# A change to a kernel

A Trainium2 kernel in Tile for eight cores. Each change is traced through the code before it is run; then its result is given, and at the end why.

## The inputs

From the reference program:

~~~python
kernel_name = 'mk_seq_preln_d1_jaxref_r8_37118f'
~~~

The reference program's inputs, by name, type and shape, before any split over the cores:

~~~text
L0_attn_x: bfloat16 [8, 512, 128]
L0_attn_w_q: bfloat16 [128, 1024]
L0_attn_w_kv: bfloat16 [128, 2048]
L0_attn_w_out: bfloat16 [1024, 128]
L0_attn_b_out: bfloat16 [128]
L0_attn_sort_w: bfloat16 [1, 12, 128, 64]
L0_ffn_attn_nw: bfloat16 [128]
L0_ffn_attn_nb: bfloat16 [128]
L0_ffn_wg: bfloat16 [128, 8]
L0_ffn_inter_w: bfloat16 [8, 128, 512]
L0_ffn_inter_b: bfloat16 [8, 512]
L0_ffn_output_w: bfloat16 [8, 512, 128]
L0_ffn_output_b: bfloat16 [8, 128]
L0_ffn_res_inter_w: bfloat16 [128, 512]
L0_ffn_res_inter_b: bfloat16 [512]
L0_ffn_res_output_w: bfloat16 [512, 128]
L0_ffn_res_output_b: bfloat16 [128]
L0_ffn_res_coef: bfloat16 [128, 2]
~~~

## The kernel

This version passes the check below.

~~~python
import numpy as np
import ml_dtypes
from concourse import bass, mybir
DT = mybir.dt
ACT = mybir.ActivationFunctionType
ALU = mybir.AluOpType
AX = mybir.AxisListType
ENG = mybir.EngineType
NEG = -30000.0
def input_shard_spec():
    return {"L0_attn_x": (("core_a", "core_b", "hbm"), None, None)}
def _consts():
    p = np.arange(128)
    ident = np.eye(128, dtype=np.float32)
    c = np.arange(64)
    u = (p % 32) // 8
    mask_s = np.where(((c[None, :] % 32) // 8) == u[:, None], 0.0, NEG)
    cb = c // 8
    d = cb[None, :] - u[:, None]
    mid = (d >= 0) & (d <= 2) & (c[None, :] < 48)
    first = mid & ~((p[:, None] < 32) & (c[None, :] < 8))
    last = mid & ~((p[:, None] >= 96) & (c[None, :] >= 40))
    ml = [np.where(m, 0.0, NEG) for m in (first, mid, last)]
    tri = (p[:, None] < p[None, :]).astype(np.float32)
    bf = ml_dtypes.bfloat16
    c1 = np.concatenate([ident.astype(bf).view(np.uint16), ident.astype(np.float16).view(np.uint16)], axis=1).view(bf)
    b16 = np.concatenate([-ident, mask_s] + ml + [tri, np.ones((128, 128)), -np.ones((128, 128))], axis=1).astype(bf)
    sel = np.zeros((128, 8, 128), np.float32)
    for e in range(8):
        sel[32 * (e % 4) + e, e, :] = 1.0
    bind = (p[:, None] // 8 == np.arange(16)[None, :]).astype(np.float32)
    rev = np.broadcast_to(8.0 - np.arange(8), (128, 8))
    f32 = np.concatenate([bind, rev, -np.ones((128, 128)), ident], axis=1)
    before = (np.arange(8)[None, :] < np.arange(8)[:, None]).astype(np.float32)
    return c1, b16, sel.reshape(128, 1024).astype(bf), f32.astype(np.float32), before.astype(np.float32)
def kernel(tc, ins, outs):
    nc = tc.nc
    F32, F16, BF = DT.float32, DT.float16, DT.bfloat16
    out = outs[0]
    c1_np, b16_np, sel_np, f32_np, before_np = _consts()
    c1_d = nc.inline_tensor(c1_np, name="c_c1")
    b16_d = nc.inline_tensor(b16_np, name="c_b16")
    sel_d = nc.inline_tensor(sel_np, name="c_sel")
    f32_d = nc.inline_tensor(f32_np, name="c_f32")
    bef_d = nc.inline_tensor(before_np, name="c_bef")
    pid = nc.sync.partition_id()
    with (
        tc.sbuf_pool(name="w", bufs=1) as W,
        tc.sbuf_pool(name="k", bufs=3) as K3,
        tc.psum_pool(name="ps", bufs=4) as PS,
        tc.psum_pool(name="pq", bufs=2) as PQ,
        tc.manual_schedule(engines={ENG.PE, ENG.Activation, ENG.DVE}),
    ):
        mm, act, V = nc.tensor.matmul, nc.scalar.activation, nc.vector
        def psum(shape=(128, 512), dtype=F32):
            return PS.tile(list(shape), dtype, tag="ps", name="ps")
        def pair():
            return PQ.tile([128, 2, 512], F32, tag="pq", name="pq")
        zz = W.tile([128, 512], BF, name="zz")
        V.memset(zz[:], 0.0)
        def warm(dst, n):
            for _ in range(n):
                mm(dst, zz[:, 0:128], zz[:, 0:dst.shape[1]], start=True, stop=True, skip_group_check=True)
        warm(pair()[:, 0], 8)
        x_sb = W.tile([128, 4, 128], BF, name="x_sb")
        nc.sync.dma_start(x_sb[:], ins["L0_attn_x"][0].rearrange("(t p) d -> p t d", p=128))
        c1 = W.tile([128, 256], BF, name="c1")
        nc.scalar.dma_start(c1[:], c1_d[:, :])
        wq = W.tile([128, 1024], BF, name="wq")
        nc.sync.dma_start(wq[:], ins["L0_attn_w_q"][:, :])
        wk = W.tile([128, 1024], BF, name="wk")
        nc.scalar.dma_start(wk[:], ins["L0_attn_w_kv"][:, 0:1024])
        cf = W.tile([128, f32_np.shape[1]], F32, name="cf")
        nc.sync.dma_start(cf[:], f32_d[:, :])
        nc.scalar.preload_act_table_set("natural_log_exp_and_others")
        sw = W.tile([128, 2, 6, 64], BF, name="sw")
        sw_src = ins["L0_attn_sort_w"][0].rearrange("(q h) (s e) v -> h e s q v", h=2, s=2)
        for s in range(2):
            for h2 in range(2):
                nc.sync.dma_start(sw[h2 * 64:(h2 + 1) * 64, s], sw_src[h2, :, s])
        cb = W.tile([128, b16_np.shape[1]], BF, name="cb")
        nc.sync.dma_start(cb[:], b16_d[:, :])
        wv = W.tile([128, 1024], BF, name="wv")
        nc.sync.dma_start(wv[:], ins["L0_attn_w_kv"][:, 1024:2048])
        wo = W.tile([128, 8, 128], BF, name="wo")
        nc.sync.dma_start(wo[:], ins["L0_attn_w_out"].rearrange("(c p) d -> p c d", p=128))
        wgb = W.tile([128, 10], BF, name="wgb")
        nwb = W.tile([128, 2], BF, name="nwb")
        rbi = W.tile([128, 4], BF, name="rbi")
        bob = W.tile([128, 128], BF, name="bob")
        x32 = W.tile([128, 4, 128], F32, name="x32")
        epsb = W.tile([128, 2], F32, name="epsb")
        nc.gpsimd.memset(epsb[:, 0:1], 1e-5)
        nc.gpsimd.memset(epsb[:, 1:2], 1e-17)
        nc.gpsimd.tensor_copy(x32[:], x_sb[:])
        nc.gpsimd.dma_start(bob[:], ins["L0_attn_b_out"][:].partition_broadcast(128))
        nc.gpsimd.dma_start(wgb[:, 0:8], ins["L0_ffn_wg"][:, :])
        nc.gpsimd.dma_start(wgb[:, 8:10], ins["L0_ffn_res_coef"][:, :])
        nc.gpsimd.dma_start(nwb[:, 0:1], ins["L0_ffn_attn_nw"][:].unsqueeze(1))
        nc.gpsimd.dma_start(nwb[:, 1:2], ins["L0_ffn_attn_nb"][:].unsqueeze(1))
        nc.gpsimd.dma_start(rbi[:], ins["L0_ffn_res_inter_b"].rearrange("(c p) -> p c", p=128))
        bef = W.tile([1, 8], F32, name="bef")
        nc.sync.dma_start(bef[:], bef_d[bass.ds(pid, 1), :])
        wr1 = W.tile([128, 512], BF, name="wr1")
        nc.sync.dma_start(wr1[:], ins["L0_ffn_res_inter_w"][:, :])
        selt = W.tile([128, 8, 128], BF, name="selt")
        nc.sync.dma_start(selt[:], sel_d[:, :].rearrange("p (e m) -> p e m", e=8))
        w1 = W.tile([128, 8, 512], BF, name="w1")
        nc.sync.dma_start(w1[:], ins["L0_ffn_inter_w"].rearrange("e m i -> m e i"))
        b1 = W.tile([128, 512], BF, name="b1")
        b2 = W.tile([128, 128], BF, name="b2")
        w2 = W.tile([128, 4, 8, 128], BF, name="w2")
        w2_src = ins["L0_ffn_output_w"].rearrange("e (c p) d -> p c e d", p=128)
        for c in range(4):
            nc.sync.dma_start(w2[:, c], w2_src[:, c])
        wr2 = W.tile([128, 4, 128], BF, name="wr2")
        nc.sync.dma_start(wr2[:], ins["L0_ffn_res_output_w"].rearrange("(c p) d -> p c d", p=128))
        ident = c1[:, 0:128]
        i16 = c1[:, 128:256].bitcast(F16)
        negid = cb[:, 0:128]
        mask_s = cb[:, 128:192]
        mask_l = [cb[:, 192 + 64 * i:256 + 64 * i] for i in range(3)]
        tri = cb[:, 384:512]
        ones16 = cb[:, 512:640]
        neg16 = cb[:, 640:768]
        bind = cf[:, 0:16]
        rev = cf[:, 16:24]
        neg1 = cf[:, 24:152]
        id32 = cf[:, 152:280]
        XA = W.tile([128, 13312], F16, name="XA")
        xnT = XA[:, 0:544]
        nc.gpsimd.memset(xnT[:, 0:8], 0.0)
        nc.gpsimd.memset(xnT[:, 520:544], 0.0)
        nc.gpsimd.memset(b1[:], 0.0)
        nc.gpsimd.memset(b2[:], 0.0)
        nc.sync.dma_start(b1[0:8], ins["L0_ffn_inter_b"][:, :])
        nc.sync.dma_start(b2[0:8], ins["L0_ffn_output_b"][:, :])
        nc.sync.dma_start(b2[8:9], ins["L0_ffn_res_output_b"][:].unsqueeze(0))
        fT = W.tile([128, 512], BF, name="fT")
        nc.gpsimd.memset(fT[:], 0.0)
        ohb = W.tile([128, 4, 128], BF, name="ohb")
        nc.gpsimd.memset(ohb[:], 0.0)
        nwf = W.tile([128, 2], F32, name="nwf")
        nc.gpsimd.tensor_copy(nwf[:], nwb[:])
        wg32 = W.tile([128, 10], F32, name="wg32")
        nc.gpsimd.tensor_copy(wg32[:], wgb[:])
        rbf = W.tile([128, 4], F32, name="rbf")
        nc.gpsimd.tensor_copy(rbf[:], rbi[:])
        xb32 = W.tile([128, 4, 128], F32, name="xb32")
        nc.gpsimd.tensor_tensor(xb32[:], x32[:], bob[:].unsqueeze(1).broadcast_to([128, 4, 128]), ALU.add)
        st = W.tile([128, 4, 6], F32, name="st")
        mv = W.tile([128, 4, 2], F32, name="mv")
        lnv = W.tile([128, 4], F32, name="lnv")
        rs = W.tile([128, 4], F32, name="rs")
        mr = W.tile([128, 4], F32, name="mr")
        rm2 = W.tile([128, 2, 4], F32, name="rm2")
        rhl = W.tile([128, 2, 2, 4], BF, name="rhl")
        brs = W.tile([128, 4, 4, 16], BF, name="brs")
        xn16 = W.tile([128, 4, 128], F16, name="xn16")
        for t in range(4):
            V.bn_stats(st[:, t], x_sb[:, t])
        for t in range(4):
            V.bn_aggr(mv[:, t], st[:, t])
        act(lnv[:], mv[:, :, 1], ACT.Ln, bias=epsb[:, 0:1])
        act(rs[:], lnv[:], ACT.Exp, scale=-0.5)
        V.tensor_tensor(rm2[:, 1], mv[:, :, 0], rs[:], ALU.mult)
        V.tensor_scalar(xn16[:, 0], x_sb[:, 0], mv[:, 0, 0:1], rs[:, 0:1], ALU.subtract, ALU.mult)
        V.tensor_copy(rm2[:, 0], rs[:])
        V.tensor_scalar(xn16[:, 1], x_sb[:, 1], mv[:, 1, 0:1], rs[:, 1:2], ALU.subtract, ALU.mult)
        V.tensor_copy(rhl[:, 0], rm2[:])
        V.tensor_scalar(xn16[:, 2], x_sb[:, 2], mv[:, 2, 0:1], rs[:, 2:3], ALU.subtract, ALU.mult)
        V.tensor_tensor(rhl[:, 1], rm2[:], rhl[:, 0], ALU.subtract)
        V.tensor_scalar(xn16[:, 3], x_sb[:, 3], mv[:, 3, 0:1], rs[:, 3:4], ALU.subtract, ALU.mult)
        V.tensor_tensor(brs[:], bind.unsqueeze(1).unsqueeze(1).broadcast_to([128, 4, 4, 16]),
                        rhl[:].rearrange("p a k t -> p (a k) t").unsqueeze(3).broadcast_to([128, 4, 4, 16]), ALU.mult)
        wqT = W.tile([128, 8, 128], BF, name="wqT")
        wkT = W.tile([128, 8, 128], BF, name="wkT")
        ptq = psum((128, 8, 128), BF)
        for j in range(8):
            nc.tensor.transpose(ptq[:, j], wq[:, j * 128:(j + 1) * 128], ident)
        nc.scalar.copy(wqT[:], ptq[:])
        ptk = psum((128, 8, 128), BF)
        for j in range(8):
            nc.tensor.transpose(ptk[:, j], wk[:, j * 128:(j + 1) * 128], ident)
        V.tensor_copy(wkT[:], ptk[:])
        ptx = psum((128, 512), F16)
        for t in range(4):
            nc.tensor.transpose(ptx[:, t * 128:(t + 1) * 128], xn16[:, t], i16)
        V.tensor_copy(xnT[:, 8:520], ptx[:])
        xTp = W.tile([128, 8, 64], F16, name="xTp")
        nc.scalar.copy(xTp[:], ptx[:].rearrange("p (v t) -> p t v", t=8))
        xbT = W.tile([128, 64], F32, name="xbT")
        pxb = psum()
        for hl in range(2):
            for t in range(4):
                mm(pxb[:, t * 16:(t + 1) * 16], x_sb[:, t], brs[:, 2 * hl, t], start=(hl == 0 and t == 0), stop=False, skip_group_check=True)
        for hl in range(2):
            mm(pxb[:, 0:64], neg16, brs[:, 2 * hl + 1].rearrange("p t b -> p (t b)"), start=False, stop=(hl == 1), skip_group_check=True)
        V.tensor_copy(xbT[:], pxb[:, 0:64])
        B32 = W.tile([128, 2, 6, 64], F32, name="B32")
        pb = [psum(), psum()]
        for q in range(6):
            for side, wT in ((0, wqT), (1, wkT)):
                for h2 in range(2):
                    rows = slice(h2 * 64, h2 * 64 + 64)
                    mm(pb[h2][:, q * 64:(q + 1) * 64], wT[rows, q + 2], sw[rows, side, q], start=(side == 0), stop=(side == 1), skip_group_check=True, tile_position=(h2 * 64, 0))
        for h2 in range(2):
            (V.tensor_copy if h2 else nc.scalar.copy)(B32[:, h2], pb[h2][:, 0:384].rearrange("p (q v) -> p q v", q=6))
        A = W.tile([128, 16, 128], F16, name="A")
        Aq = A[:, :].rearrange("p (q h) d -> p q h d", h=2)
        def emit_A(g, evs, mid=None):
            pa = [psum(), psum()]
            for j in range(4):
                for h2 in range(2):
                    rows = slice(h2 * 64, h2 * 64 + 64)
                    mm(pa[h2][:, j * 128:(j + 1) * 128], wqT[rows, 4 * g + j], wkT[rows, 4 * g + j], start=True, stop=True,
                       skip_group_check=True, tile_position=(h2 * 64, 0))
            for h2 in range(2):
                if h2 and mid:
                    mid()
                evs[h2](Aq[:, 4 * g:4 * g + 4, h2], pa[h2][:].rearrange("p (j d) -> p j d", j=4))
        emit_A(0, (nc.scalar.copy, nc.scalar.copy))
        xnP = W.tile([128, 4, 128], F16, name="xnP")
        ptp = psum((128, 4, 128), F16)
        for m in range(4):
            nc.tensor.transpose(ptp[:, m], xTp[:, 2 * m:2 * m + 2].rearrange("p t v -> p (t v)"), i16)
        nc.scalar.copy(xnP[:], ptp[:])
        pr = psum()
        for h2 in range(2):
            mm(pr[h2 * 64:h2 * 64 + 64, 0:384], xbT[:], B32[:, h2].rearrange("p q v -> p (q v)"), start=True, stop=True)
        prv = pr[:, 0:384].rearrange("p (q v) -> p q v", q=6)
        rm = [W.tile([128, 3], F32, name=f"rm{k}") for k in range(2)]
        rx = [W.tile([128, 3, 64], F32, name=f"rx{k}") for k in range(2)]
        rr = [W.tile([128, 3], F32, name=f"rr{k}") for k in range(2)]
        R16 = [W.tile([128, 3, 64], F16, name=f"R16{k}") for k in range(2)]
        RT = [W.tile([128, 3, 128], F16, name=f"RT{k}") for k in range(2)]
        G = W.tile([128, 16, 512], F16, name="G")
        def emit_G(k, on_v):
            pg = pair()
            for j in range(2):
                mm(pg[:, j], A[:, 2 * k + j], xnT[:, 8:520], start=True, stop=True)
            sc = 1.0 if k < 2 else 0.125
            if on_v:
                V.tensor_scalar(G[:, 2 * k:2 * k + 2], pg[:], sc, None, ALU.mult)
            else:
                act(G[:, 2 * k:2 * k + 2], pg[:], ACT.Copy, scale=sc)
        Xv = XA[:, 544:544 + 6144].rearrange("p (h u t) -> p t h u", h=12, t=8)
        def emit_Xr(half, m):
            px = [psum(), psum()]
            for t2 in range(2):
                rows = slice(t2 * 64, t2 * 64 + 64)
                mm(px[t2][:, 0:384], xnP[rows, m], RT[half][rows].rearrange("p q u -> p (q u)"), start=True, stop=True, tile_position=(t2 * 64, 0))
            for t2 in range(2):
                (V.tensor_copy if t2 else nc.scalar.copy)(Xv[:, 2 * m + t2, half * 6:half * 6 + 6], px[t2][:, 0:384].rearrange("p (h u) -> p h u", h=6))
        def emit_RT(k):
            ptr = psum((128, 3, 128), F16)
            for q in range(3):
                for t2 in range(2):
                    nc.tensor.transpose(ptr[t2 * 64:t2 * 64 + 64, q], R16[k][:, q], i16)
            V.tensor_copy(RT[k][:], ptr[:])
        XT = W.tile([128, 4, 12, 128], F16, name="XT")
        def emit_XT(t):
            for k in range(2):
                pt = psum((128, 6, 128), F16)
                for j in range(6):
                    o = 544 + (6 * k + j) * 512 + t * 128
                    nc.tensor.transpose(pt[:, j], XA[:, o:o + 128], i16)
                (V.tensor_copy if k and t else nc.scalar.copy)(XT[:, t, 6 * k:6 * k + 6], pt[:])
        xs = W.tile([128, 2, 4, 128], F16, name="xs")
        def emit_xs():
            for s in range(2):
                pt = psum((128, 4, 128), F16)
                for t in range(4):
                    o = 32 * s + t * 128
                    nc.tensor.transpose(pt[:, t], xnT[:, o:o + 128], i16)
                V.tensor_copy(xs[:, s], pt[:])
        wvT = W.tile([128, 8, 128], BF, name="wvT")
        VO = W.tile([128, 16, 128], F16, name="VO")
        VOq = VO[:, :].rearrange("p (q h) d -> p q h d", h=2)
        def emit_wvT():
            pt = psum((128, 8, 128), BF)
            for j in range(8):
                nc.tensor.transpose(pt[:, j], wv[:, j * 128:(j + 1) * 128], ident)
            V.tensor_copy(wvT[:], pt[:])
        def emit_VO(g):
            pa = psum()
            h2, lo = g % 2, (g // 2) * 4
            rows = slice(h2 * 64, h2 * 64 + 64)
            for j in range(4):
                mm(pa[:, j * 128:(j + 1) * 128], wvT[rows, lo + j], wo[rows, lo + j], start=True, stop=True, skip_group_check=True)
            act(VOq[:, lo:lo + 4, h2], pa[:].rearrange("p (j d) -> p j d", j=4), ACT.Copy, scale=64.0)
        emit_A(1, (nc.scalar.copy, nc.scalar.copy))
        H2 = (0, 1)
        pk = [prv[:, 3 * k:3 * k + 3] for k in H2]
        for k in H2:
            V.tensor_reduce(rm[k][:], pk[k], AX.X, ALU.max)
        for k in H2:
            V.tensor_scalar(rm[k][:], rm[k][:], 0.0, None, ALU.max)
        for k in H2:
            V.scalar_tensor_tensor(rx[k][:], pk[k], 0.0, rm[k][:].unsqueeze(2).broadcast_to([128, 3, 64]), ALU.max, ALU.subtract)
        for k in H2:
            act(rx[k][:], rx[k][:], ACT.Exp)
        for k in H2:
            V.tensor_reduce(rr[k][:], rx[k][:], AX.X, ALU.add)
        for k in H2:
            V.reciprocal(rr[k][:], rr[k][:])
        for k in H2:
            V.tensor_tensor(R16[k][:], rx[k][:], rr[k][:].unsqueeze(2).broadcast_to([128, 3, 64]), ALU.mult)
        emit_G(0, False)
        emit_G(1, False)
        emit_RT(0)
        emit_RT(1)
        emit_Xr(0, 0)
        emit_Xr(0, 1)
        emit_G(2, False)
        emit_Xr(0, 2)
        emit_Xr(0, 3)
        emit_G(3, True)
        emit_G(4, False)
        x1 = W.tile([128, 4, 128], F32, name="x1")
        psv, Ps, PTs, mxs, o16s, oTs = {}, {}, {}, {}, {}, {}
        pov = {}
        GRP = ((0, 6), (6, 11), (11, 16))
        def emit_S(i):
            t, half = divmod(i, 2)
            ps = psum()
            pv = ps[:].rearrange("p (h j) -> p h j", h=8)
            psv[i] = pv
            if half == 0:
                ml = mask_l[0 if t == 0 else 2 if t == 3 else 1]
                mm(pv[:, 0:4], ident, ml.unsqueeze(1).broadcast_to([128, 4, 64]), start=True, stop=False, skip_group_check=True)
                mm(pv[:, 4:8], ident, mask_s.unsqueeze(1).broadcast_to([128, 4, 64]), start=False, stop=False, skip_group_check=True)
            else:
                mm(pv, ident, mask_s.unsqueeze(1).broadcast_to([128, 8, 64]), start=True, stop=False, skip_group_check=True)
            for hh in range(8):
                h = half * 8 + hh
                for b in range(4):
                    rows = slice(b * 32, b * 32 + 32)
                    tok = t * 128 + b * 32
                    gl = G[:, h, tok:tok + 32]
                    if h < 4:
                        mm(pv[rows, hh, 0:48], gl, xnT[:, tok:tok + 48], start=False, stop=False, skip_group_check=True)
                    else:
                        d = 536 + (h - 4) * 512
                        keys = XA[:, 8 + tok:8 + tok + 2 * d].rearrange("p (s c) -> p s c", s=2)[:, :, 0:32]
                        mm(pv[rows, hh].rearrange("p (s c) -> p s c", s=2), gl, keys, start=False, stop=False, skip_group_check=True)
        def emit_M(i):
            mxs[i] = K3.tile([128, 8], BF, name="mx")
            V.tensor_reduce(mxs[i][:], psv[i], AX.X, ALU.max)
        def emit_XE(i):
            mm(psv[i], negid, mxs[i][:].unsqueeze(2).broadcast_to([128, 8, 64]), start=False, stop=True, skip_group_check=True)
            Ps[i] = K3.tile([128, 8, 64], F16, name="P")
            act(Ps[i][:], psv[i], ACT.Exp)
        Pn = {}
        sms = {}
        def emit_SUMa(i):
            sm = sms[i] = K3.tile([128, 2, 8], F32, name="sm")
            V.tensor_reduce(sm[:, 0], Ps[i][:], AX.X, ALU.add)
            if i == 7:
                emit_G2(1)
            V.reciprocal(sm[:, 1], sm[:, 0])
        def emit_SUMb(i):
            Pn[i] = K3.tile([128, 8, 64], F16, name="Pn")
            (V if i == 7 else nc.gpsimd).tensor_tensor(Pn[i][:], Ps[i][:], sms[i][:, 1].unsqueeze(2).broadcast_to([128, 8, 64]), ALU.mult)
        def emit_T(i):
            t, half = divmod(i, 2)
            if half == 0:
                PTs[t] = K3.tile([128, 16, 2, 32], F16, name="PT")
            V.transpose(PTs[t][:, half * 8:half * 8 + 8].rearrange("p h s q -> p (h s q)"), Pn[i][:].rearrange("p h j -> p (h j)"))
        def emit_AVm(i):
            t, half = divmod(i, 2)
            PT = PTs[t]
            if i in (5, 7):
                bk = [psum() for _ in range(4)]
            else:
                avs = [pair(), pair()]
                bk = [avs[b // 2][:, b % 2] for b in range(4)]
            B4 = [(b, slice(b * 32, b * 32 + 32)) for b in range(4)]
            def o(b, h0, h1):
                return bk[b][:, h0 * 32:h1 * 32].rearrange("p (h q) -> p h q", q=32)
            if half == 0:
                for s in range(2):
                    for b, rows in B4:
                        mm(o(b, 0, 4), xs[rows, s, t], PT[rows, 0:4, s], start=(s == 0), stop=False, skip_group_check=True, tile_position=(b * 32, 0))
            lo = 4 if half == 0 else 0
            for b, rows in B4:
                mm(o(b, lo, 8), xn16[rows, t], PT[rows, half * 8 + lo:half * 8 + 8, 0], start=(half == 1), stop=False, skip_group_check=True, tile_position=(b * 32, 0))
            for hh in range(lo, 8):
                h = half * 8 + hh
                for b, rows in B4:
                    mm(o(b, hh, hh + 1), XT[rows, t, h - 4], PT[rows, h:h + 1, 1], start=False, stop=(hh == 7), skip_group_check=True, tile_position=(b * 32, 0))
            avt[i] = bk if i in (5, 7) else avs
        avt = {}
        def emit_AVe(i, k, ev):
            t, half = divmod(i, 2)
            if half == 0 and k == 0:
                oTs[t] = K3.tile([128, 16, 4, 32], F16, name="oT")
            if i in (5, 7):
                for b in (2 * k, 2 * k + 1) if i == 5 else (k,):
                    ev(oTs[t][:, half * 8:half * 8 + 8, b], avt[i][b][:, 0:256].rearrange("p (h q) -> p h q", q=32))
                return
            dst = oTs[t][:, half * 8:half * 8 + 8, 2 * k:2 * k + 2].rearrange("p h b q -> p b h q")
            src = avt[i][k][:, :, 0:256].rearrange("p b (h q) -> p b h q", q=32)
            ev(dst, src)
        st2 = W.tile([128, 4, 6], F32, name="st2")
        mv2 = W.tile([128, 4, 2], F32, name="mv2")
        l2 = W.tile([128, 4, 2], F32, name="l2")
        rsz = W.tile([128, 4, 2], F32, name="rsz")
        z = W.tile([128, 4, 128], F32, name="z")
        a32 = W.tile([128, 512], F32, name="a32")
        a16 = W.tile([128, 512], BF, name="a16")
        base = W.tile([128, 4, 128], F32, name="base")
        bs = W.tile([128, 4, 2], F32, name="bs")
        lg = W.tile([128, 4, 10], F32, name="lg")
        pws = {}
        def emit_W(t, half):
            if half == 0:
                pws[t] = avt[6][1][:, 1, 256:384] if t == 2 else psum()[:, 0:128]
            for h in range(half * 8, half * 8 + 8):
                mm(pws[t], oTs[t][:, h].rearrange("p b q -> p (b q)"), VO[:, h], start=(h == 0 and t != 2), stop=(h == 15), skip_group_check=True)
        def emit_X1(t):
            V.scalar_tensor_tensor(x1[:, t], pws[t], 1.0 / 64.0, xb32[:, t], ALU.mult, ALU.add)
        def emit_B2(t):
            V.bn_stats(st2[:, t], x1[:, t])
        def emit_G2(t):
            V.bn_aggr(mv2[:, t], st2[:, t])
        def emit_L1(t):
            act(l2[:, t, 1:2], mv2[:, t, 1:2], ACT.Ln, bias=epsb[:, 1:2])
            act(rsz[:, t, 1:2], l2[:, t, 1:2], ACT.Exp, scale=-0.5)
        def emit_Z(t, eng):
            eng.tensor_scalar(z[:, t], x1[:, t], mv2[:, t, 0:1], rsz[:, t, 1:2], ALU.subtract, ALU.mult)
        def emit_rs1():
            act(l2[:, :, 0], mv2[:, :, 1], ACT.Ln, bias=epsb[:, 0:1])
            act(rsz[:, :, 0], l2[:, :, 0], ACT.Exp, scale=-0.5)
            nc.gpsimd.tensor_tensor(bs[:, :, 1], rsz[:, :, 0], mv2[:, :, 0], ALU.mult)
            nc.gpsimd.tensor_scalar(bs[:, :, 0], rsz[:, :, 0], 1.0, None, ALU.add)
        def emit_base():
            for t in range(4):
                nc.gpsimd.tensor_scalar(base[:, t], x1[:, t], bs[:, t, 0:1], bs[:, t, 1:2], ALU.mult, ALU.subtract)
        pzs = {}
        def emit_ZT(t):
            cols = slice(t * 128, t * 128 + 128)
            if t not in pzs:
                pzs[t] = avt[6][0][:, 0, 256:512] if t == 1 else psum()[:, 0:256]
            pz = pzs[t]
            if t == 1:
                mm(pz[:, 0:128], z[:, t], id32, start=False, stop=True, is_transpose=True, skip_group_check=True)
            else:
                nc.tensor.transpose(pz[:, 0:128], z[:, t], id32)
            act(a32[:, cols], pz[:, 0:128], ACT.Identity, scale=nwf[:, 0:1], bias=nwf[:, 1:2])
            nc.gpsimd.tensor_copy(a16[:, cols], a32[:, cols])
        def emit_LG(t):
            pl = pzs[t]
            mm(pl[:, 128:138], a32[:, t * 128:(t + 1) * 128], wg32[:], start=(t != 1), stop=True, skip_group_check=True)
            nc.scalar.copy(lg[:, t], pl[:, 128:138])
        emit_S(0)
        emit_M(0)
        emit_G(5, False)
        emit_Xr(1, 0)
        emit_XE(0)
        emit_Xr(1, 1)
        emit_SUMa(0)
        emit_SUMb(0)
        emit_G(6, True)
        emit_Xr(1, 2)
        emit_Xr(1, 3)
        emit_G(7, False)
        todo = {}
        def at(i, f, *a):
            todo.setdefault(i, []).append((f, a))
        def run(i):
            for f, a in todo.pop(i, []):
                f(*a)
        def wln(t):
            emit_W(t, 0)
            emit_W(t, 1)
            emit_X1(t)
            emit_B2(t)
        for i in range(1, 8):
            if i > 2:
                emit_XE(i - 1)
            if i == 6:
                emit_G2(0)
                emit_L1(0)
                emit_Z(0, nc.gpsimd)
            if i == 7:
                emit_ZT(0)
            emit_S(i)
            emit_M(i)
            if i == 5:
                wln(0)
            if i == 7:
                emit_W(1, 0)
                emit_XE(7)
                emit_LG(0)
                emit_W(1, 1)
            if i > 1:
                emit_SUMa(i - 1)
                emit_SUMb(i - 1)
            if i >= 2:
                emit_T(i - 2)
            if i == 1:
                emit_xs()
                emit_XT(0)
                emit_XE(1)
                emit_wvT()
            if i in (2, 4, 6):
                emit_XT(i // 2)
            if i >= 3:
                emit_AVm(i - 3)
                if i == 7:
                    emit_X1(1)
                    emit_B2(1)
                for k in range(2):
                    emit_AVe(i - 3, k, nc.scalar.copy)
            if i in (2, 3):
                emit_VO(2 * i - 4)
                emit_VO(2 * i - 3)
        m8 = W.tile([128, 4], F32, name="m8")
        m2 = W.tile([128, 4], F32, name="m2")
        s8 = W.tile([128, 4], F32, name="s8")
        s2 = W.tile([128, 4], F32, name="s2")
        r8 = W.tile([128, 4], F32, name="r8")
        ex = W.tile([128, 4, 10], F32, name="ex")
        oh = W.tile([128, 4, 8], F32, name="oh")
        f9 = W.tile([128, 4, 9], F32, name="f9")
        g1 = W.tile([128, 4], F32, name="g1")
        ohT = W.tile([128, 512], BF, name="ohT")
        ae = W.tile([128, 8, 512], BF, name="ae")
        g = W.tile([128, 4, 512], BF, name="g")
        rg = W.tile([128, 4, 512], BF, name="rg")
        ohv = ohb[:].rearrange("p t (r c) -> p t r c", c=32)
        def bc(a, n):
            return a.unsqueeze(2).broadcast_to([128, a.shape[1], n])
        def gate_a(lo, hi, part=None):
            n = hi - lo
            sl = slice(lo, hi)
            if part in (None, 0):
                V.tensor_reduce(m8[:, sl], lg[:, sl, 0:8], AX.X, ALU.max)
            if part in (None, 1):
                V.tensor_tensor(oh[:, sl], lg[:, sl, 0:8], bc(m8[:, sl], 8), ALU.is_equal)
            if part in (None, 2):
                V.tensor_tensor(oh[:, sl], oh[:, sl], rev.unsqueeze(1).broadcast_to([128, n, 8]), ALU.mult)
        def gate_b(lo, hi):
            sl = slice(lo, hi)
            V.tensor_reduce(s8[:, sl], oh[:, sl], AX.X, ALU.max)
        def gate_c(lo, hi):
            n = hi - lo
            sl = slice(lo, hi)
            V.tensor_tensor(ohv[:, sl, :, 0:8], oh[:, sl].unsqueeze(2).broadcast_to([128, n, 4, 8]),
                            s8[:, sl].unsqueeze(2).unsqueeze(3).broadcast_to([128, n, 4, 8]), ALU.is_equal)
        def gate_d(lo, hi):
            pt = psum((128, 512), BF)
            for t in range(lo, hi):
                nc.tensor.transpose(pt[:, t * 128:(t + 1) * 128], ohb[:, t], ident)
            V.tensor_copy(ohT[:, lo * 128:hi * 128], pt[:, lo * 128:hi * 128])
        L = {}
        S2 = {}
        def sel(k, jj):
            cols = slice(k * 256, k * 256 + 256)
            for j in range(2 * jj, 2 * jj + 2):
                S2[k, j] = psum()
            for j in range(2 * jj, 2 * jj + 2):
                rows = slice(j * 32, j * 32 + 32)
                for r in range(2):
                    mm(S2[k, j][:, r * 256:(r + 1) * 256], selt[rows, r * 4 + j], ohT[rows, cols], start=(r == 0), stop=True,
                       tile_position=(j * 32, 0), skip_group_check=True)
        def ae_ev(k, j):
            cols = slice(k * 256, k * 256 + 256)
            aej = ae[:].rearrange("p (r j) c -> p j r c", j=4)[:, j, :, cols]
            V.tensor_tensor(aej, S2[k, j][:].rearrange("p (r c) -> p r c", r=2),
                            a16[:, cols].unsqueeze(1).broadcast_to([128, 2, 256]), ALU.mult)
        def l1_dst(k, c):
            return L[k][:, c // 2, (c % 2) * 256:(c % 2) * 256 + 256]
        def l1_bias(k, cs=range(4)):
            for c in cs:
                mm(l1_dst(k, c), b1[:, c * 128:(c + 1) * 128], ohT[:, k * 256:k * 256 + 256], start=(c % 2 == 0), stop=False, skip_group_check=True)
        def l1(k, j, cs=range(4)):
            for c in cs:
                for e in (j, j + 4):
                    mm(l1_dst(k, c), w1[:, e, c * 128:(c + 1) * 128], ae[:, e, k * 256:k * 256 + 256], start=False, stop=(e == 7), skip_group_check=True)
        def gelu(k):
            for m in range(2):
                act(g[:, 2 * m:2 * m + 2, k * 256:k * 256 + 256], L[k][:, m].rearrange("p (c n) -> p c n", c=2), ACT.Gelu_apprx_tanh)
        q1 = {}
        def r1(c):
            q1[c] = psum()
            mm(q1[c][:], wr1[:, c * 128:(c + 1) * 128], a16[:], start=True, stop=True)
        def r1g(c):
            act(rg[:, c], q1[c][:], ACT.Gelu_apprx_tanh, bias=rbf[:, c:c + 1])
        emit_SUMa(7)
        emit_L1(1)
        emit_Z(1, nc.gpsimd)
        emit_T(6)
        emit_SUMb(7)
        emit_AVm(5)
        warm(avt[5][3][:, 256:512], 10)
        emit_AVe(5, 0, nc.scalar.copy)
        emit_AVe(5, 1, nc.scalar.copy)
        emit_T(7)
        emit_AVm(6)
        emit_ZT(1)
        emit_W(2, 0)
        emit_AVm(7)
        emit_AVe(6, 0, nc.scalar.copy)
        emit_AVe(6, 1, V.tensor_copy)
        emit_LG(1)
        emit_W(2, 1)
        emit_AVe(7, 0, nc.scalar.copy)
        emit_AVe(7, 2, V.tensor_copy)
        emit_AVe(7, 1, nc.scalar.copy)
        gate_a(0, 2, 0)
        emit_AVe(7, 3, V.tensor_copy)
        emit_W(3, 0)
        emit_W(3, 1)
        gate_a(0, 2, 1)
        emit_X1(2)
        gate_a(0, 2, 2)
        emit_B2(2)
        gate_b(0, 2)
        emit_G2(2)
        emit_L1(2)
        emit_Z(2, nc.gpsimd)
        gate_c(0, 2)
        emit_X1(3)
        for k in range(2):
            L[k] = pair()
        gate_d(0, 2)
        pzs[2] = psum()[:, 0:256]
        warm(L[1][:, 1, 0:256], 1)
        emit_B2(3)
        sel(0, 0)
        emit_G2(3)
        emit_L1(3)
        emit_ZT(2)
        ae_ev(0, 0)
        l1_bias(0)
        emit_LG(2)
        emit_Z(3, V)
        emit_ZT(3)
        ae_ev(0, 1)
        l1(0, 0, (0, 1))
        emit_LG(3)
        sel(0, 1)
        l1(0, 0, (2, 3))
        gate_a(2, 4)
        nc.gpsimd.tensor_tensor(ex[:, :, 0:8], lg[:, :, 0:8], bc(m8[:], 8), ALU.subtract)
        gate_b(2, 4)
        gate_c(2, 4)
        ae_ev(0, 2)
        nc.gpsimd.tensor_copy(oh[:], ohb[:, :, 0:8])
        l1(0, 1)
        gate_d(2, 4)
        V.tensor_tensor(m2[:], lg[:, :, 8], lg[:, :, 9], ALU.max)
        nc.gpsimd.tensor_tensor(ex[:, :, 8:10], lg[:, :, 8:10], bc(m2[:], 2), ALU.subtract)
        emit_rs1()
        act(ex[:], ex[:], ACT.Exp)
        ae_ev(0, 3)
        sel(1, 0)
        ae_ev(1, 0)
        l1(0, 2)
        pc = psum()
        for t in range(4):
            mm(pc[:, 0:8], ones16, ohb[:, t, 0:8], start=(t == 0), stop=(t == 3))
        cnt = W.tile([1, 8], F32, name="cnt")
        nc.scalar.copy(cnt[:], pc[0:1, 0:8])
        ae_ev(1, 1)
        l1(0, 3)
        sel(1, 1)
        gelu(0)
        emit_base()
        ae_ev(1, 2)
        ae_ev(1, 3)
        l1_bias(1)
        plc = psum()
        lv = plc[:, 0:32].rearrange("p (t e) -> p t e", e=8)
        first = True
        for t in range(4):
            for s in range(t):
                mm(lv[:, t], ones16, ohb[:, s, 0:8], start=first, stop=False, skip_group_check=True)
                first = False
            mm(lv[:, t], tri, ohb[:, t, 0:8], start=first, stop=True, skip_group_check=True)
            first = False
        lvs = W.tile([128, 4, 8], F32, name="lvs")
        nc.scalar.copy(lvs[:], lv)
        l1(1, 0)
        r1(0)
        r1(1)
        r1g(0)
        r1g(1)
        l1(1, 1)
        allc = W.tile([1, 8, 8], F32, name="allc")
        with tc.collective(replica_groups=[list(range(8))], shared_outs=[allc[:]], sems=1) as cc:
            (recv,) = cc.sems
            inc = cc.remote_dma_broadcast_einops(allc[:], cnt[:], remote_sem=recv, repeat="R p f -> S p R f")
            cc.wait_inc(recv, inc, acquire=[allc[:]])
        V.tensor_reduce(s8[:], ex[:, :, 0:8], AX.X, ALU.add)
        V.tensor_reduce(s2[:], ex[:, :, 8:10], AX.X, ALU.add)
        V.reciprocal(r8[:], s8[:])
        V.reciprocal(s2[:], s2[:])
        V.tensor_tensor(f9[:, :, 8], ex[:, :, 8], s2[:], ALU.mult)
        V.tensor_tensor(g1[:], ex[:, :, 9], s2[:], ALU.mult)
        V.tensor_tensor(g1[:], g1[:], r8[:], ALU.mult)
        am = W.tile([1, 8, 8], F32, name="am")
        off = W.tile([1, 8], F32, name="off")
        V.tensor_tensor(am[:], allc[:], bef[:].unsqueeze(2).broadcast_to([1, 8, 8]), ALU.mult)
        V.tensor_reduce(off[:], am[:].rearrange("p r e -> p e r"), AX.X, ALU.add, negate=True)
        l1(1, 2)
        r1(2)
        r1(3)
        r1g(2)
        r1g(3)
        poff = psum()
        mm(poff[:, 0:8], neg1[0:1, :], off[:], start=True, stop=True)
        l1(1, 3)
        gelu(1)
        loc = W.tile([128, 4, 8], F32, name="loc")
        V.tensor_tensor(loc[:], lvs[:], poff[:, 0:8].unsqueeze(1).broadcast_to([128, 4, 8]), ALU.add)
        V.tensor_tensor(loc[:], loc[:], oh[:], ALU.mult)
        V.tensor_reduce(s2[:], loc[:], AX.X, ALU.add)
        V.scalar_tensor_tensor(g1[:], s2[:], 511.5, g1[:], ALU.is_lt, ALU.mult)
        V.tensor_tensor(f9[:, :, 0:8], oh[:], bc(g1[:], 8), ALU.mult)
        py, p2 = {}, {}
        def y(t, mid=None):
            tok = slice(t * 128, t * 128 + 128)
            if t < 3:
                yp = pair()
                py[t] = [yp[:, 0], yp[:, 1], yp]
                order = [(c, eh) for c in range(4) for eh in range(2)]
            else:
                py[t] = [psum()[:], psum()[:]]
                order = [(c, eh) for eh in range(2) for c in range(4)]
            for k, (c, eh) in enumerate(order):
                if k == 6 and mid is not None:
                    mid()
                mm(py[t][eh], g[:, c, tok], w2[:, c, eh * 4:eh * 4 + 4].rearrange("p e d -> p (e d)"), start=(c == 0), stop=(c == 3))
        ym, y2 = {}, {}
        def yr(t):
            tok = slice(t * 128, t * 128 + 128)
            p2[t] = psum()
            for c in range(4):
                mm(p2[t][:, 0:128], rg[:, c, tok], wr2[:, c], start=(c == 0), stop=(c == 3))
            ym[t] = K3.tile([128, 9, 128], BF, name="ym")
            act(ym[t][:, 8], p2[t][:, 0:128], ACT.Copy, scale=f9[:, t, 8:9])
        def yev(t):
            y2[t] = K3.tile([128, 4, 128], BF, name="y2")
            if t < 3:
                V.tensor_tensor(ym[t][:, 0:8], py[t][2][:].rearrange("p k (e d) -> p (k e) d", e=4),
                                f9[:, t, 0:8].unsqueeze(2).broadcast_to([128, 8, 128]), ALU.mult)
                V.tensor_tensor(y2[t][:], ym[t][:, 0:4], ym[t][:, 4:8], ALU.add)
            else:
                for eh in range(2):
                    V.tensor_tensor(ym[t][:, eh * 4:eh * 4 + 4], py[t][eh].rearrange("p (e d) -> p e d", e=4),
                                    f9[:, t, eh * 4:eh * 4 + 4].unsqueeze(2).broadcast_to([128, 4, 128]), ALU.mult)
        fin = [W.tile([128, 128], BF, name=f"fin{t}") for t in range(4)]
        every = [W.tile([128, 8, 128], BF, name=f"every{t}") for t in range(4)]
        def yfin(t):
            tok = slice(t * 128, t * 128 + 128)
            pfin = psum()
            mm(pfin[:, 0:128], fT[:, tok], b2[:], start=True, stop=False)
            mm(pfin[:, 0:128], ident, ym[t][:, 8], start=False, stop=False)
            src = [y2[t][:, e] for e in range(4)] if t < 3 else [ym[t][:, e] for e in range(8)]
            for e, a in enumerate(src):
                mm(pfin[:, 0:128], ident, a, start=False, stop=(e == len(src) - 1))
            return V.tensor_tensor(fin[t][:], pfin[:, 0:128], base[:, t], ALU.add)
        with tc.collective(replica_groups=[list(range(8))], shared_outs=[e[:] for e in every], sems=4) as cc:
            def cast(t):
                inc = cc.remote_dma_broadcast_einops(every[t][:], fin[t][:], remote_sem=cc.sems[t], repeat="R p f -> S p R f")
                cc.wait_inc(cc.sems[t], inc, acquire=[every[t][:]])
            def store(t, after=None):
                st = nc.sync.dma_start(out.rearrange("r (t p) d -> t p r d", p=128)[t], every[t][:])
                if after is not None:
                    tc.add_manual_dep(st.ins, after.ins.name, mybir.DependencyInfo(mybir.DependencyClass.Sync, mybir.DependencyReason.DATA),
                                      reason="store behind the last broadcast")
            def send(t):
                cast(t)
                store(t)
            yr(0)
            y(0)
            pf = psum()
            for t in range(4):
                nc.tensor.transpose(pf[0:9, t * 128:(t + 1) * 128], f9[:, t], id32)
            nc.scalar.copy(fT[0:9, :], pf[0:9, :])
            yev(0)
            yr(1)
            y(1, lambda: yfin(0))
            send(0)
            yev(1)
            yr(2)
            y(2, lambda: yfin(1))
            send(1)
            yev(2)
            yr(3)
            y(3, lambda: yfin(2))
            cast(2)
            yev(3)
            last = yfin(3)
            store(2, last)
            send(3)
~~~

## The check

Each version is built for the chip and then run in the instruction-level simulator with its race detector on. The run must end, and the outputs must be finite and agree with the reference within bounds. A version can fail by a data race, a semaphore race, a deadlock, NaN or inf, wrong values, a read of memory that it has not written, or a refusal by the build. The simulator fills memory that was never written with NaN and refuses most reads of bytes that still belong to an earlier tile. Tile gives a tile its slot at its first write; tiles of one tag take their slots in the order in which the code first writes them, while other ready work may be reordered; a deadlock over slots is found when the kernel is built.

## Change 1, to the kernel above

~~~diff
--- before.py
+++ after.py
@@ -7,6 +7,7 @@
 AX = mybir.AxisListType
 ENG = mybir.EngineType
 NEG = -30000.0
+ORDER = ((0, 0), (1, 0), (2, 0), (0, 1), (1, 1), (2, 1), (3, 0), (3, 1))
 def input_shard_spec():
     return {"L0_attn_x": (("core_a", "core_b", "hbm"), None, None)}
 def _consts():
@@ -240,7 +241,10 @@
             for j in range(2):
                 mm(pg[:, j], A[:, 2 * k + j], xnT[:, 8:520], start=True, stop=True)
             sc = 1.0 if k < 2 else 0.125
-            if on_v:
+            if on_v is None:
+                act(G[:, 2 * k], pg[:, 0], ACT.Copy, scale=sc)
+                V.tensor_scalar(G[:, 2 * k + 1], pg[:, 1], sc, None, ALU.mult)
+            elif on_v:
                 V.tensor_scalar(G[:, 2 * k:2 * k + 2], pg[:], sc, None, ALU.mult)
             else:
                 act(G[:, 2 * k:2 * k + 2], pg[:], ACT.Copy, scale=sc)
@@ -259,13 +263,12 @@
                     nc.tensor.transpose(ptr[t2 * 64:t2 * 64 + 64, q], R16[k][:, q], i16)
             V.tensor_copy(RT[k][:], ptr[:])
         XT = W.tile([128, 4, 12, 128], F16, name="XT")
-        def emit_XT(t):
-            for k in range(2):
-                pt = psum((128, 6, 128), F16)
-                for j in range(6):
-                    o = 544 + (6 * k + j) * 512 + t * 128
-                    nc.tensor.transpose(pt[:, j], XA[:, o:o + 128], i16)
-                (V.tensor_copy if k and t else nc.scalar.copy)(XT[:, t, 6 * k:6 * k + 6], pt[:])
+        def emit_XT(t, k, ev):
+            pt = psum((128, 6, 128), F16)
+            for j in range(6):
+                o = 544 + (6 * k + j) * 512 + t * 128
+                nc.tensor.transpose(pt[:, j], XA[:, o:o + 128], i16)
+            ev(XT[:, t, 6 * k:6 * k + 6], pt[:])
         xs = W.tile([128, 2, 4, 128], F16, name="xs")
         def emit_xs():
             for s in range(2):
@@ -289,40 +292,36 @@
             for j in range(4):
                 mm(pa[:, j * 128:(j + 1) * 128], wvT[rows, lo + j], wo[rows, lo + j], start=True, stop=True, skip_group_check=True)
             act(VOq[:, lo:lo + 4, h2], pa[:].rearrange("p (j d) -> p j d", j=4), ACT.Copy, scale=64.0)
-        emit_A(1, (nc.scalar.copy, nc.scalar.copy))
-        H2 = (0, 1)
-        pk = [prv[:, 3 * k:3 * k + 3] for k in H2]
-        for k in H2:
+        pk = [prv[:, 3 * k:3 * k + 3] for k in range(2)]
+        def emit_R1(k):
             V.tensor_reduce(rm[k][:], pk[k], AX.X, ALU.max)
-        for k in H2:
             V.tensor_scalar(rm[k][:], rm[k][:], 0.0, None, ALU.max)
-        for k in H2:
             V.scalar_tensor_tensor(rx[k][:], pk[k], 0.0, rm[k][:].unsqueeze(2).broadcast_to([128, 3, 64]), ALU.max, ALU.subtract)
-        for k in H2:
             act(rx[k][:], rx[k][:], ACT.Exp)
-        for k in H2:
+        def emit_R2(k):
             V.tensor_reduce(rr[k][:], rx[k][:], AX.X, ALU.add)
-        for k in H2:
             V.reciprocal(rr[k][:], rr[k][:])
-        for k in H2:
             V.tensor_tensor(R16[k][:], rx[k][:], rr[k][:].unsqueeze(2).broadcast_to([128, 3, 64]), ALU.mult)
+        emit_R1(0)
         emit_G(0, False)
+        emit_R1(1)
+        emit_R2(0)
         emit_G(1, False)
         emit_RT(0)
-        emit_RT(1)
         emit_Xr(0, 0)
         emit_Xr(0, 1)
         emit_G(2, False)
         emit_Xr(0, 2)
         emit_Xr(0, 3)
-        emit_G(3, True)
-        emit_G(4, False)
+        emit_G(3, None)
+        emit_R2(1)
+        emit_A(1, (nc.scalar.copy, nc.scalar.copy))
         x1 = W.tile([128, 4, 128], F32, name="x1")
         psv, Ps, PTs, mxs, o16s, oTs = {}, {}, {}, {}, {}, {}
         pov = {}
         GRP = ((0, 6), (6, 11), (11, 16))
         def emit_S(i):
-            t, half = divmod(i, 2)
+            t, half = ORDER[i]
             ps = psum()
             pv = ps[:].rearrange("p (h j) -> p h j", h=8)
             psv[i] = pv
@@ -357,18 +356,18 @@
             sm = sms[i] = K3.tile([128, 2, 8], F32, name="sm")
             V.tensor_reduce(sm[:, 0], Ps[i][:], AX.X, ALU.add)
             if i == 7:
-                emit_G2(1)
+                emit_G2(0)
             V.reciprocal(sm[:, 1], sm[:, 0])
         def emit_SUMb(i):
             Pn[i] = K3.tile([128, 8, 64], F16, name="Pn")
             (V if i == 7 else nc.gpsimd).tensor_tensor(Pn[i][:], Ps[i][:], sms[i][:, 1].unsqueeze(2).broadcast_to([128, 8, 64]), ALU.mult)
         def emit_T(i):
-            t, half = divmod(i, 2)
+            t, half = ORDER[i]
             if half == 0:
-                PTs[t] = K3.tile([128, 16, 2, 32], F16, name="PT")
+                PTs[t] = W.tile([128, 16, 2, 32], F16, name=f"PT{t}")
             V.transpose(PTs[t][:, half * 8:half * 8 + 8].rearrange("p h s q -> p (h s q)"), Pn[i][:].rearrange("p h j -> p (h j)"))
         def emit_AVm(i):
-            t, half = divmod(i, 2)
+            t, half = ORDER[i]
             PT = PTs[t]
             if i in (5, 7):
                 bk = [psum() for _ in range(4)]
@@ -392,9 +391,9 @@
             avt[i] = bk if i in (5, 7) else avs
         avt = {}
         def emit_AVe(i, k, ev):
-            t, half = divmod(i, 2)
+            t, half = ORDER[i]
             if half == 0 and k == 0:
-                oTs[t] = K3.tile([128, 16, 4, 32], F16, name="oT")
+                oTs[t] = W.tile([128, 16, 4, 32], F16, name=f"oT{t}")
             if i in (5, 7):
                 for b in (2 * k, 2 * k + 1) if i == 5 else (k,):
                     ev(oTs[t][:, half * 8:half * 8 + 8, b], avt[i][b][:, 0:256].rearrange("p (h q) -> p h q", q=32))
@@ -415,9 +414,9 @@
         pws = {}
         def emit_W(t, half):
             if half == 0:
-                pws[t] = avt[6][1][:, 1, 256:384] if t == 2 else psum()[:, 0:128]
+                pws[t] = avt[2 * t + 2][1][:, 1, 256:384] if t in (1, 2) else psum()[:, 0:128]
             for h in range(half * 8, half * 8 + 8):
-                mm(pws[t], oTs[t][:, h].rearrange("p b q -> p (b q)"), VO[:, h], start=(h == 0 and t != 2), stop=(h == 15), skip_group_check=True)
+                mm(pws[t], oTs[t][:, h].rearrange("p b q -> p (b q)"), VO[:, h], start=(h == 0 and t not in (1, 2)), stop=(h == 15), skip_group_check=True)
         def emit_X1(t):
             V.scalar_tensor_tensor(x1[:, t], pws[t], 1.0 / 64.0, xb32[:, t], ALU.mult, ALU.add)
         def emit_B2(t):
@@ -441,9 +440,9 @@
         def emit_ZT(t):
             cols = slice(t * 128, t * 128 + 128)
             if t not in pzs:
-                pzs[t] = avt[6][0][:, 0, 256:512] if t == 1 else psum()[:, 0:256]
+                pzs[t] = avt[6][0][:, 1 - t, 256:512] if t < 2 else psum()[:, 0:256]
             pz = pzs[t]
-            if t == 1:
+            if t < 2:
                 mm(pz[:, 0:128], z[:, t], id32, start=False, stop=True, is_transpose=True, skip_group_check=True)
             else:
                 nc.tensor.transpose(pz[:, 0:128], z[:, t], id32)
@@ -451,71 +450,59 @@
             nc.gpsimd.tensor_copy(a16[:, cols], a32[:, cols])
         def emit_LG(t):
             pl = pzs[t]
-            mm(pl[:, 128:138], a32[:, t * 128:(t + 1) * 128], wg32[:], start=(t != 1), stop=True, skip_group_check=True)
+            mm(pl[:, 128:138], a32[:, t * 128:(t + 1) * 128], wg32[:], start=(t > 1), stop=True, skip_group_check=True)
             nc.scalar.copy(lg[:, t], pl[:, 128:138])
         emit_S(0)
+        emit_RT(1)
+        emit_S(1)
         emit_M(0)
+        emit_G(4, False)
+        emit_XE(0)
+        emit_M(1)
+        emit_Xr(1, 0)
+        emit_XE(1)
+        emit_Xr(1, 1)
         emit_G(5, False)
-        emit_Xr(1, 0)
-        emit_XE(0)
-        emit_Xr(1, 1)
         emit_SUMa(0)
         emit_SUMb(0)
-        emit_G(6, True)
+        emit_S(2)
+        emit_M(2)
         emit_Xr(1, 2)
+        emit_SUMa(1)
+        emit_SUMb(1)
+        emit_G(6, False)
+        emit_XE(2)
         emit_Xr(1, 3)
-        emit_G(7, False)
-        todo = {}
-        def at(i, f, *a):
-            todo.setdefault(i, []).append((f, a))
-        def run(i):
-            for f, a in todo.pop(i, []):
-                f(*a)
-        def wln(t):
-            emit_W(t, 0)
-            emit_W(t, 1)
-            emit_X1(t)
-            emit_B2(t)
-        for i in range(1, 8):
-            if i > 2:
+        emit_G(7, None)
+        emit_xs()
+        emit_T(0)
+        emit_XT(0, 0, nc.scalar.copy)
+        SC, VC = nc.scalar.copy, V.tensor_copy
+        EXTRA = {3: ((emit_XT, 1, 0, SC), (emit_wvT,)),
+                 4: ((emit_XT, 2, 0, VC), (emit_VO, 0)),
+                 5: ((emit_XT, 0, 1, SC), (emit_XT, 1, 1, VC), (emit_VO, 1)),
+                 6: ((emit_XT, 2, 1, VC), (emit_VO, 2), (emit_VO, 3)),
+                 7: ((emit_XT, 3, 0, VC), (emit_XT, 3, 1, SC))}
+        for i in range(3, 8):
+            if i > 3:
                 emit_XE(i - 1)
-            if i == 6:
-                emit_G2(0)
-                emit_L1(0)
-                emit_Z(0, nc.gpsimd)
-            if i == 7:
-                emit_ZT(0)
             emit_S(i)
             emit_M(i)
-            if i == 5:
-                wln(0)
             if i == 7:
-                emit_W(1, 0)
+                emit_W(0, 0)
                 emit_XE(7)
-                emit_LG(0)
-                emit_W(1, 1)
-            if i > 1:
-                emit_SUMa(i - 1)
-                emit_SUMb(i - 1)
-            if i >= 2:
-                emit_T(i - 2)
-            if i == 1:
-                emit_xs()
-                emit_XT(0)
-                emit_XE(1)
-                emit_wvT()
-            if i in (2, 4, 6):
-                emit_XT(i // 2)
-            if i >= 3:
-                emit_AVm(i - 3)
-                if i == 7:
-                    emit_X1(1)
-                    emit_B2(1)
-                for k in range(2):
-                    emit_AVe(i - 3, k, nc.scalar.copy)
-            if i in (2, 3):
-                emit_VO(2 * i - 4)
-                emit_VO(2 * i - 3)
+                emit_W(0, 1)
+            emit_SUMa(i - 1)
+            emit_SUMb(i - 1)
+            emit_T(i - 2)
+            emit_AVm(i - 3)
+            if i == 7:
+                emit_X1(0)
+                emit_B2(0)
+            for k in range(2):
+                emit_AVe(i - 3, k, SC)
+            for f, *a in EXTRA[i]:
+                f(*a)
         m8 = W.tile([128, 4], F32, name="m8")
         m2 = W.tile([128, 4], F32, name="m2")
         s8 = W.tile([128, 4], F32, name="s8")
@@ -589,21 +576,30 @@
         def r1g(c):
             act(rg[:, c], q1[c][:], ACT.Gelu_apprx_tanh, bias=rbf[:, c:c + 1])
         emit_SUMa(7)
-        emit_L1(1)
-        emit_Z(1, nc.gpsimd)
+        emit_L1(0)
+        emit_Z(0, nc.gpsimd)
         emit_T(6)
         emit_SUMb(7)
         emit_AVm(5)
-        warm(avt[5][3][:, 256:512], 10)
+        emit_W(1, 0)
+        emit_W(1, 1)
+        warm(avt[5][3][:, 256:512], 5)
         emit_AVe(5, 0, nc.scalar.copy)
         emit_AVe(5, 1, nc.scalar.copy)
+        emit_X1(1)
         emit_T(7)
+        emit_B2(1)
+        emit_G2(1)
         emit_AVm(6)
-        emit_ZT(1)
+        emit_ZT(0)
+        emit_L1(1)
         emit_W(2, 0)
         emit_AVm(7)
+        emit_Z(1, V)
+        emit_ZT(1)
         emit_AVe(6, 0, nc.scalar.copy)
         emit_AVe(6, 1, V.tensor_copy)
+        emit_LG(0)
         emit_LG(1)
         emit_W(2, 1)
         emit_AVe(7, 0, nc.scalar.copy)
~~~

### Trace

1. Hunks in diff order.
- `ORDER` replaces `divmod(i, 2)`, so index i maps to (t, half).
- `emit_G` gains a split mode: ACT evacuates `pg[:, 0]`, DVE evacuates `pg[:, 1]`.
- `emit_XT` handles one (t, k) and takes its evacuator.
- The routing softmax becomes `emit_R1`/`emit_R2`; `emit_A(1)` and `emit_RT(1)` move later.
- `emit_G2(0)` replaces `emit_G2(1)` inside `emit_SUMa(7)`.
- `PT` and `oT` move from K3 (bufs 3) to W, four names each.
- `pws[1]` moves to `avt[4][1][:, 1, 256:384]`; `pzs[0]` moves to `avt[6][0][:, 1, 256:512]`; both lose `start`.
- Prologue, loop (now 3..7, with `EXTRA`) and tail are reordered.

2. Are G and the keys ready for each score block? `emit_S(0)`, `(1)` and `(2)` are half 0, heads 0..7, which need G pairs 0..3 and XA heads 0..3. `emit_G(0..3)` and `emit_Xr(0, 0..3)` precede `emit_S(0)`, and `Xr` half 0 writes heads 0..5. G pairs 0..3 need A heads 0..7, from `emit_A(0)`. `emit_S(3)` is (0,1), heads 8..15: G 4..7 and XA heads 4..11. `emit_G(4..7)` and `emit_Xr(1, 0..3)` all precede the loop, and `emit_A(1)` precedes `emit_G(4)`. The highest key access for h=15 has d = 536 + 11·512 = 6168, and the slice end 8+480+2·6168 = 12824 sits inside 13312.

3. Routing: `emit_R1(0)`, `emit_R1(1)` read `pr` before any later ps tile needs its slot. `emit_R2(0)` precedes `emit_RT(0)`; `emit_R2(1)` precedes `emit_RT(1)`, which precedes `emit_Xr(1, 0)`. DVE runs R1(0), R1(1), R2(0), and R2(0) waits only for an ACT exp issued before it. There is no cycle.

4. Split G: each half is [128, 512] on both sides, in separate banks of the pair, so ACT and DVE do not meet in a bank. Both engines may read PSUM.

5. Softmax pipeline indices. XE(0), XE(1), XE(2) run before the loop; i=4..7 give XE(3)..XE(6), then XE(7). SUM(0), SUM(1) run before; i=3..7 give SUM(2)..SUM(6); SUM(7) is in the tail. T(0) is before the loop, then T(1)..T(5), with T(6), T(7) in the tail. Each T(i) follows SUMb(i). K3 tags with three slots: Pn[3] at i=4 needs T(0), already issued; Ps[3] needs SUMb(0), also issued. Pn[7], written by DVE, needs T(4) from i=6. These rotate without a wait on later work.

6. Is XT written before each AV? AVm(0) needs XT[0] entries 0..3: `emit_XT(0, 0, ...)`. AVm(1) at i=4: XT(1,0) from EXTRA[3]. AVm(2) at i=5: XT(2,0) from EXTRA[4]. AVm(3) at i=6 is (0,1), entries 4..11: XT(0,0) and XT(0,1) from EXTRA[5]. AVm(4) at i=7: XT(1,1), also EXTRA[5]. AVm(5): XT(2,1), EXTRA[6]. AVm(6), AVm(7): XT(3,0), XT(3,1), EXTRA[7]. `emit_xs` is before the loop. `emit_wvT` is EXTRA[3], VO(0..3) are EXTRA[4..6], and the first `emit_W` is at i=7. Every read has its writer earlier.

7. PT and oT lifetimes. `PTs[t]` is created at half 0 (i = 0, 1, 2, 6) and half 1 follows for each t, so no KeyError. `oTs[t]` is created at k=0 of AVe(0), AVe(1), AVe(2), AVe(6). W(0,0) and W(0,1) at i=7 need AVe(0) and AVe(3), the latter at i=6. W(1,1) needs AVe(4) at i=7, W(2,1) needs AVe(5), W(3) needs AVe(6) and AVe(7). The names are distinct, so bufs=1 suffices.

8. Space: PT grows from 6144 to 8192 B and oT from 12288 to 16384 B, +6144. A rough sum: XA 26624, G 16384, XT 12288, other W tiles about 125 KB, K3 remainder about 16.4 KB, PT and oT 24576; about 205,000 B. The Trainium skill's SBUF page gives about 208 KiB usable, 212,992 B. About 8 KB remains.

9. Accumulation bits for `pws[1]`. AVm(4) is half 1: in each bank one `mm(o(b, 0, 8), ..., start=True)` is followed by non-start matmuls into columns 0:256. The PSUM page says a starting matmul clears the whole 2 KiB bank over the quadrants written; its output covers 128 partitions, so columns 256:384 have clear bits. W(1)'s h=0 matmul then overwrites and h=1..15 add. Could another start hit that bank before X1(1)? The `warm` targets `avt[5][3]`, a ps tile; no new pair is opened between AVm(4) and AVm(6). The sum is safe.

10. Slot release: AVm(6) takes both pq slots, so `avt[4]` must be free. Its last accessors are AVe(4) and X1(1), and the text has `emit_X1(1)` before `emit_AVm(6)`. X1(1) on DVE waits W(1), which PE issues before AVm(6). DVE ahead of X1(1) holds T(6) and SUMb(7), which depend on XE(7), already issued. No loop of waits.

11. `pzs[0]`: AVm(6) is (3,0); its s=0 matmul starts bank 1 as well as bank 0, so columns 256:512 are clear in both. The transpose is 4-byte with `start=False` and overwrites; LG(0) writes columns 384:394, whose bits are clear, so it overwrites too. `pws[2]` is in `avt[6][1][:, 1]`, another bank. Does the full-row transpose collide with row tile 32's preceding matmuls? It uses every row group, and the TensorE page says matmuls start and end in program order, so they do not run beside it.

12. Tail order. B2(0) at i=7 precedes G2(0) in SUMa(7), then L1(0), Z(0), ZT(0). X1(1), B2(1), G2(1), L1(1), Z(1, V), ZT(1). ZT(1) on PE waits Z(1), which waits ACT's L1(1), which sits after ZT(0)'s activation, whose transpose PE issued earlier. AVm(7) needs four ps slots, freed by AVe(5) ahead of ZT(0) on ACT. LG(0), LG(1) copies precede `gate_a(0, 2, 0)`. L[k] pairs are first written after X1(2) and those copies, so that slot wait closes.

13. ps slots in the prologue: S(0), RT(1), S(1) hold three; XE(0) frees one, and Xr(1,0) finds room. S(2), Xr(1,2), XE(2), Xr(1,3): at Xr(1,3) the waits are on exps and copies already issued. At i=7 psv[7], pws[0] and two XT tiles are all evacuated before AVm(5) takes four.

14. Removed names: `todo`, `at`, `run`, `wln`, `H2` have no later use in the printed code. `(emit_wvT,)` unpacks with an empty `a`.

15. Weighing: nothing found fails. The riskiest new access is W(1)'s non-start accumulation into AVm(4)'s bank, closed by `start=(half == 1)` in AVm(4) and by `emit_X1(1)` standing before `emit_AVm(6)`. Residual doubt lies in the space sum. The forecast is a pass.

Verdict before the run: it passes the check (chance of passing: 88 in 100).

### Result

The version passed the check.

## Why change 1 passed

A near version deadlocked:

~~~text
concourse.bass_interp.DeadlockException: Deadlock detected!
Tile ps_1172 (needed by I-1176, InstMatmult from kernel.py::386) is waiting for a slot of tag 'ps' (without tag= or offset=, a tile's tag is its name) of pool 'ps' (bufs=4); all of that tag's slots are held by ps_1160, ps_1169, ps_1170, ps_1171.
If the tiles on a line above must be live at the same time, raise bufs= for their tag or give some of them another tag.
Core 0, ins I-1177, InstMatmult from kernel.py::390 deadlocked waiting for instruction I-1176, InstMatmult from kernel.py::386 to start in instruction I-1177
[cut]
~~~

From that version to this one:

~~~diff
--- before.py
+++ after.py
@@ -415,7 +415,7 @@
         def emit_W(t, half):
             if half == 0:
-                pws[t] = avt[6][1][:, 1, 256:384] if t == 2 else psum()[:, 0:128]
+                pws[t] = avt[2 * t + 2][1][:, 1, 256:384] if t in (1, 2) else psum()[:, 0:128]
             for h in range(half * 8, half * 8 + 8):
-                mm(pws[t], oTs[t][:, h].rearrange("p b q -> p (b q)"), VO[:, h], start=(h == 0 and t != 2), stop=(h == 15), skip_group_check=True)
+                mm(pws[t], oTs[t][:, h].rearrange("p b q -> p (b q)"), VO[:, h], start=(h == 0 and t not in (1, 2)), stop=(h == 15), skip_group_check=True)
         def emit_X1(t):
             V.scalar_tensor_tensor(x1[:, t], pws[t], 1.0 / 64.0, xb32[:, t], ALU.mult, ALU.add)
@@ -581,6 +581,6 @@
         emit_T(6)
         emit_SUMb(7)
+        emit_AVm(5)
         emit_W(1, 0)
-        emit_AVm(5)
         emit_W(1, 1)
         warm(avt[5][3][:, 256:512], 5)
~~~

AVm(5) is the tight place. For `i in (5, 7)` it executes `bk = [psum() for _ in range(4)]`, and tag `ps` has `bufs=4`, so any ps tile still live on entry must be releasable without a PE instruction that comes after AVm(5).

The near version broke that. Its `pws[1]` was `psum()[:, 0:128]`, first written by `emit_W(1, 0)` ahead of `emit_AVm(5)`. `emit_W(1, 1)`, which completes the sum, stood behind AVm(5), and `emit_X1(1)`, the only reader, behind that. The message fits: ps_1172 waits while ps_1160, ps_1169, ps_1170 and ps_1171 hold the slots. Likely ps_1160 is `pws[1]` and the other three are AVm(5)'s banks 0 to 2; the message does not name them. I-1176 is then the fourth bank's matmul, and I-1177 is the next PE instruction behind it.

The passing version puts `pws[1]` in `avt[2 * t + 2][1][:, 1, 256:384]`, the pair tile of AVm(4), and issues both W(1) halves after AVm(5). Each AVm(5) bank then only needs slots whose readers are already issued. `emit_X1(1)` before `emit_AVm(6)` frees that pair in turn. The deciding rule, four slots for the tag, is in the code and the message. Either edit alone was not run.

In the original kernel `emit_W(1, 1)` and `emit_X1(1)` preceded `emit_AVm(5)`.

On a chip. No chip run of this version is shown, and a pass in the simulator leaves that open.

The trace in hindsight. The forecast was right. Step 13 decided it, counting the tiles ahead of AVm(5), with step 10 closing the pair slot; neither said that a ps tile for `pws[1]` would block AVm(5).

Step 8 is false: "other W tiles about 125 KB". Recounted they are 108,248 B unpadded. With 26,624 + 16,384 + 12,288 + 16,368 + 24,576 the total is 204,488 B, so about 8,000 B remain; its own terms would exceed 212,992 B.

Step 11's "so they do not run beside it" does not follow from program order: the Trainium skill's TensorE page gives ordered starts and ends, yet lets row tiles overlap. The transpose shares its row groups with row tile 32, which may keep the two apart, but the page does not measure that case.

Step 10 is false of T(6): it reads `Pn[6]`, which depends on XE(6) and not on XE(7). XE(6) is issued earlier still, so its conclusion stands.

The result settles the space doubt. No step rested on left-out lines.

To carry over. When an accumulation's PSUM tile is opened early in a reordered PE stream whose order `manual_schedule` fixes, count the slots of its tag at each block that takes all of them, and check that its last writer and its reader do not stand behind that block.
